# A change to a kernel

A Trainium2 kernel in raw Bass. Each change is traced through the code before it is run; then its result is given, and at the end why.

## The inputs

From the reference program:

~~~python
kernel_name = 'mk_adj_resnorm_d4_adj_64_8d98d6'
~~~

The reference program's inputs, by name, type and shape:

~~~text
x: float32 [16, 1024, 64]
adj: int32 [16, 1024, 1024]
L0_gnn_W: float32 [64, 64]
L0_gnn_a: float32 [128]
L1_gnn_W: float32 [64, 64]
L1_gnn_a: float32 [128, 1]
L1_gnn_bias: float32 [1, 64]
L2_gnn_Wq: float32 [64, 512]
L2_gnn_bq: float32 [512]
L2_gnn_Wk: float32 [64, 512]
L2_gnn_bk: float32 [512]
L2_gnn_Wv: float32 [64, 512]
L2_gnn_bv: float32 [512]
L2_gnn_edge_bias: float32 [5, 8]
L2_gnn_Wp: float32 [512, 64]
L2_gnn_bp: float32 [64]
L3_gnn_lin_w: float32 [64, 64]
L3_gnn_lin_b: float32 [64]
L3_gnn_W_w: float32 [64, 128]
L3_gnn_a: float32 [64, 1]
~~~

## The kernel

This version passes the check below. Parts that the changes do not touch are left out, as marked.

~~~python
from contextlib import ExitStack
import concourse.bass as bass
from concourse import mybir
F32 = mybir.dt.float32
F32R = mybir.dt.float32r
BF16 = mybir.dt.bfloat16
I32 = mybir.dt.int32
ALU = mybir.AluOpType
ACT = mybir.ActivationFunctionType
AX = mybir.AxisListType
P = 128
B, N, F = 16, 1024, 64
NT = N // P
H, HP = 8, 4
TYPES = 5
HALF = N // 2
MASKED = -9.0e15
CODE = 2.0 ** -100
ALPHA = (0.2, 0.1, 0.2)
GAIN = tuple((1.0 - a) / a for a in ALPHA)
EPS = 1e-5
L2_0 = 2 * NT
L3_0 = L2_0 + H * NT
TILES = L3_0 + NT
STEPS2 = HP * NT
PVS = NT // 2 * 2 + STEPS2 + NT
GROUPS = NT * 16
ACT_UNITS = ((2, 3), (3,))
KEEP = (36, 42, 32)
SIDE = {name: n for n, name in enumerate((
    ("column", 0), ("values", 0), ("values", 1), ("q", 0), ("q", 1), ("beta", 0), ("u3", 0),
                                          ("values", 3), ("column", 3)))}
def extra_use(s):
    pair, t = divmod(s, NT)
    if t == 2 and pair:
        return ("heads", pair - 1)
    if pair + 1 < HP:
        return {3: ("q", 2 * pair + 2), 4: ("q", 2 * pair + 3), 5: ("vw", pair + 1)}.get(t)
    return None
def transposer_uses():
    uses = []
    for layer in range(2):
        uses += [("column", 1)] if layer else []
        uses += [("tile", layer * NT + t) for t in range(NT)]
        uses += [("out", layer), ("xT", layer)]
    uses += [("vw", 0)]
    for s in range(STEPS2):
        if extra_use(s):
            uses.append(extra_use(s))
        uses += [("tile", L2_0 + 2 * s), ("tile", L2_0 + 2 * s + 1)]
    uses += [("heads", HP - 1), ("xT", 2), ("v3", 0)]
    uses += [("tile", L3_0 + t) for t in range(NT)]
    uses += [("out", 3)]
    return {name: n for n, name in enumerate(uses)}
def build(nc, x, xT, adj, W0, W0T, a0T, W1, W1T, a1T, bias1, WqT, bq, WkT, bk, WvT, bv, edge_bias, Wp, bp,
          lin_w, lin_wT, lin_b, W_wT, a3, out):
    TU = transposer_uses()
    USES = len(TU)
    with ExitStack() as ctx:
        def sb(name, shape, dt=F32):
            return ctx.enter_context(nc.sbuf_tensor(name, shape, dt))
        def sem(name):
            return ctx.enter_context(nc.semaphore(name))
        psum = ctx.enter_context(nc.psum_tensor("psum", [P, 8, HALF], F32))
        def banks(first):
            return psum[:, first:first + 2, :].rearrange("p a b -> p (a b)")
        score = [banks(0), banks(2)]
        turn = banks(4)
        outT = banks(6)
        adj_in = sb("adj_in", [P, 2, N], I32)
        mask_next = sb("mask_next", [P, NT, N], BF16)
        mask = sb("mask", [P, NT, N], BF16)
        no_edge = sb("no_edge", [P, N], BF16)
        work = sb("work", [P, 20, N])
# ... lines 75 to 81 left out
        vw = sb("vw", [P, 2, NT, P])
# ... lines 83 to 88 left out
        zb = sb("zb", [P, NT, F])
# ... lines 90 to 104 left out
        WS = sb("WS", [F, 2, F + 1])
        WD = sb("WD", [F, 2, P])
# ... lines 107 to 109 left out
        delta = sb("delta", [P, TYPES, H])
# ... lines 111 to 123 left out
        G = sb("G", [F + 1, 2, 2, F])
# ... lines 125 to 134 left out
        probs = [work[:, i, :] for i in range(4)]
        probsT = [work[:, 4 + i, :] for i in range(4)]
        ring = [[work[:, 8 + 4 * s + i, :] for i in range(4)] for s in range(3)]
        ring.append([work[:, i, :] for i in (2, 3, 6, 7)])
        v3 = vw[:, 0, :, :].rearrange("p a b -> p (a b)")
        s_load = sem("s_load")
        s_const = sem("s_const")
        s_setup_mm = sem("s_setup_mm")
        s_setup = sem("s_setup")
# ... lines 144 to 147 left out
        s_xin_free = sem("s_xin_free")
        s_adj = [sem(f"s_adj{i}") for i in range(2)]
        s_adj_free = sem("s_adj_free")
# ... lines 151 to 159 left out
        s_leaky = sem("s_leaky")
        s_probs = sem("s_probs")
        s_turned = sem("s_turned")
        s_turn_free = sem("s_turn_free")
        s_hi = sem("s_hi")
        s_pv = sem("s_pv")
        s_out_copied = sem("s_out_copied")
# ... lines 167 to 181 left out
        SETUP = 18
        HIS = 3 + H + 1
        FROM_ONE = (s_turn_free, s_turned, s_probs, s_pv, s_ring_free, s_store)
        ONE = 1
        def in_sbuf(eng, g, name):
            eng.wait_ge(s_turn_free, ONE + g * USES + TU[name] + 1)
        def side_in_sbuf(eng, g, name):
            by_dve = (("column", 0), ("q", 0), ("q", 1), ("column", 3))
            mine = [n for n in SIDE if (n in by_dve) == (name in by_dve)]
            eng.wait_ge(s_side_dve if name in by_dve else s_side_act, g * len(mine) + mine.index(name) + 1)
        def side_filled(eng, g, name):
            eng.wait_ge(s_side, g * len(SIDE) + SIDE[name] + 1)
        block = ctx.enter_context(nc.Block())
        def rows(ap):
            return ap.rearrange("(t p) f -> p t f", p=P)
        loads = []
        @block.sync
        def _(sp):
            def load(dst, src):
                loads.append(1)
                with nc.allow_non_contiguous_dma(reason="small constants"):
                    sp.dma_start(dst, src).then_inc(s_load, 16)
            def load_x(g):
                sp.dma_start(x_in[:], x[bass.ds(g, 1)].rearrange("a (t p) f -> p (a t) f", p=P)).then_inc(s_xin, 16)
                sp.dma_start(xT_in[:], xT[bass.ds(g, 1)].rearrange("a f n -> f (a n)")).then_inc(s_xin, 16)
            def load_adj(g, before):
                for t in range(NT):
                    if before is not None or t >= 2:
                        sp.wait_ge(s_adj_free, (0 if before is None else before * NT + NT) + t - 1)
                    sp.dma_start(adj_in[:, t % 2, :],
                                 adj[bass.ds(g, 1), t * P:(t + 1) * P, :].rearrange("a p j -> p (a j)")).then_inc(s_adj[t % 2], 16)
            def store(g):
                sp.wait_ge(s_xn, g * 8 + 8)
                sp.dma_start(out[bass.ds(g, 1)].rearrange("a (t p) f -> p (a t) f", p=P), yout[:]).then_inc(s_store, 16)
            load(WS[:, 0, 0:F], W0)
            load(WS[:, 1, 0:F], W1)
# ... lines 218 to 236 left out
            load(bp_b[:], bp.partition_broadcast(P))
            load(eb[:], edge_bias.partition_broadcast(P))
            load_x(0)
            load_adj(0, None)
            with sp.Fori(0, B - 1) as g:
                sp.wait_ge(s_xin_free, g + 1)
                load_x(g + 1)
                load_adj(g + 1, g)
                store(g)
            sp.wait_ge(s_xin_free, B)
            load_x(B - 1)
            store(B - 1)
            sp.wait_ge(s_store, ONE + 16 * B)
        LOADED = 16 * len(loads)
        @block.tensor
        def _(pe):
            def fill(g, name):
                pe.wait_ge(s_turn_free, ONE + g * USES + TU[name])
            def filled(ins):
                ins.then_inc(s_turned, 1)
            pe.wait_ge(s_load, LOADED)
# ... lines 258 to 263 left out
            for s in range(2):
                mm = pe.matmul(psum[0:F + 1, 4, s * F:(s + 1) * F], lin_s, WwT_s[:, s, :], start=True, stop=True)
            mm.then_inc(s_setup_mm, 1)
            pe.wait_ge(s_setup, SETUP)
            pe.wait_ge(s_const, 6)
            def slot_free(g, n):
                if n < 2:
                    if n:
                        pe.wait_ge(s_probs, ONE + g * TILES)
                elif n < L3_0 + 2:
                    pe.wait_ge(s_leaky, g * L3_0 + n - 1)
                else:
                    pe.wait_ge(s_probs, ONE + g * TILES + n - 1)
            def scores(g, n):
                slot = score[n % 2]
                if n < L2_0:
                    t, parts = n % NT, ((row0[:], q_hi[:, 0, 0, :]),)
                else:
                    s, h = divmod(n - L2_0, 2)
                    pair, t = divmod(s, NT)
                    rows_ = slice(t * P, (t + 1) * P)
                    parts = ((q_hi[:, pair % 2, h, rows_], x_split[:]), (q_lo[:, pair % 2, h, rows_], x_split[:]))
                    if t == 0:
                        (in_sbuf if pair else side_in_sbuf)(pe, g, ("q", 2 * pair + h))
                slot_free(g, n)
                if n < NT:
                    pe.wait_ge(s_mask, g * NT + n + 1)
                for c in range(2):
                    cols = slice(c * HALF, (c + 1) * HALF)
                    pe.matmul(slot[:, cols], ident_b[:], mask[:, t, cols], start=True, stop=False)
                for k, (left, right) in enumerate(parts):
                    for c in range(2):
                        cols = slice(c * HALF, (c + 1) * HALF)
                        mm = pe.matmul(slot[:, cols], left, right[:, cols], start=False, stop=(k == len(parts) - 1))
                mm.then_inc(s_scores, 1)
            def turn_tile(g, n):
                fill(g, ("tile", n))
                pe.wait_ge(s_probs, ONE + g * TILES + n + 1)
                src = probs[n % 4] if n < L3_0 else probs[n % 2]
                for j in range(NT):
                    mm = pe.transpose(turn[:, j * P:(j + 1) * P], src[:, j * P:(j + 1) * P], ident[:])
                filled(mm)
            def pv_single(g, t, n, last):
                in_sbuf(pe, g, ("tile", n))
                src = probsT[n % 4] if n < L3_0 else probsT[n % 2]
                value = values[0 if n < NT else 1 if n < L2_0 else 3]
                for j in range(NT):
                    half = slice(F * (j % 2), F * (j % 2) + F)
                    mm = pe.matmul(outT[half, t * P:(t + 1) * P], value[:, j, :], src[:, j * P:(j + 1) * P],
                                   start=(j < 2), stop=(j >= NT - 2))
                if last:
                    mm.then_inc(s_pv, 1)
            def pv_pair(g, s, part):
                pair, t = divmod(s, NT)
                n = L2_0 + 2 * s
                if part == 0:
                    if t == 0:
                        in_sbuf(pe, g, ("vw", pair))
                        pe.wait_ge(s_out_copied, g * 14 + 4 + 2 * pair)
                    if s == 0:
                        side_in_sbuf(pe, g, ("beta", 0))
                    in_sbuf(pe, g, ("tile", n + 1))
                for j in range(part * NT // 2, (part + 1) * NT // 2):
                    for h in range(2):
                        mm = pe.matmul(outT[F * h:F * h + F, t * P:(t + 1) * P], vw[:, pair % 2, j, F * h:F * h + F],
                                       probsT[(n + h) % 4][:, j * P:(j + 1) * P], start=(j == 0), stop=(j == NT - 1))
                if part == 1:
                    mm.then_inc(s_pv, 1)
            def turn_out(g, name, copied):
                fill(g, name)
                for t in range(NT):
                    if t % (NT // 2) == 0:
                        pe.wait_ge(s_out_copied, g * 14 + 2 * copied - 1 + t // (NT // 2))
                    mm = pe.transpose(turn[:, t * P:(t + 1) * P], heads_T[:, t * P:(t + 1) * P], ident[:])
                filled(mm)
            def turn_x(g, layer):
                free = pe.to_reg(ONE + g * USES + TU[("xT", layer)])
                for t in range(NT):
                    if t % (NT // 2) == 0:
                        normed = pe.to_reg(g * 8 + 2 * layer + t // (NT // 2) + 1)
                        pe.wait_ge(s_setup, SETUP)
                        if t == 0:
                            pe.wait_ge(s_turn_free, free)
                        pe.wait_ge(s_xn, normed)
                    if layer == 1:
                        mm = pe.transpose(turn[:, t * P:(t + 1) * P], xdup[:, t, :, :].rearrange("p a b -> p (a b)"),
                                          ident[:])
                    else:
                        mm = pe.transpose(turn[0:F, t * P:(t + 1) * P], xdup[:, t, 0, :], ident[:])
                filled(mm)
                keep_clock(g, None, 6)
            def keep_clock(g, n, count):
                if n is not None:
                    slot_free(g, n)
                for i in range(count):
                    pe.matmul(score[0][:, 0:HALF], ident_b[:], mask[:, 0, 0:HALF], start=True, stop=True)
            def side(ins):
                ins.then_inc(s_side, 1)
            def from_xT(dst, weights, src=xTa):
                for c in range(2):
                    mm = pe.matmul(dst[:, c * HALF:(c + 1) * HALF], weights, src[:, c * HALF:(c + 1) * HALF],
                                   start=True, stop=True)
                return mm
            def A_of(h):
                return Aq[:, h, :, :].rearrange("p a b -> p (a b)")
            def G_of(s):
                return G[:, s, :, :].rearrange("p a b -> p (a b)")
            def make_vw(g, pair):
                fill(g, ("vw", pair))
                for j in range(NT):
                    mm = pe.matmul(turn[:, j * P:(j + 1) * P], xTa[:, j * P:(j + 1) * P],
                                   Cv[:, 2 * pair:2 * pair + 2, :].rearrange("p a b -> p (a b)"), start=True, stop=True)
                filled(mm)
# ... lines 377 to 390 left out
            def column0(g):
                pe.wait_ge(s_xin, g * 32 + 32)
                side(from_xT(score[0], WD[:, 0, :], xT_in[:]))
            def first_scores(g, n):
                if n == 0:
                    side_in_sbuf(pe, g, ("values", 0))
                scores(g, n)
# ... lines 398 to 415 left out
            with pe.Fori(0, B) as g:
# ... lines 417 to 446 left out
                for s in range(STEPS2):
                    pair, t = divmod(s, NT)
                    n = L2_0 + 2 * s
                    more = s + 1 < STEPS2
                    extra = extra_use(s)
                    late = s >= 2 and t != 1
                    if more:
                        scores(g, n + 2)
                    if extra:
# ... lines 456 to 459 left out
                            filled(from_xT(turn, A_of(extra[1])))
                        else:
                            make_vw(g, extra[1])
                    if late:
                        pv_pair(g, s - 2, 1)
                    if not extra:
                        turn_tile(g, n)
                        if more:
                            scores(g, n + 3)
                    if s:
                        pv_pair(g, s - 1, 0)
                        if t == 0:
                            pv_pair(g, s - 1, 1)
                    if extra:
                        turn_tile(g, n)
                        if more:
                            scores(g, n + 3)
                    turn_tile(g, n + 1)
                pv_pair(g, STEPS2 - 2, 1)
                pv_pair(g, STEPS2 - 1, 0)
                pv_pair(g, STEPS2 - 1, 1)
                turn_out(g, ("heads", HP - 1), 2 + HP)
                keep_clock(g, L3_0, KEEP[2])
                turn_x(g, 2)
                in_sbuf(pe, g, ("xT", 2))
                fill(g, ("v3", 0))
                filled(from_xT(turn, G_of(1)))
                pe.wait_ge(s_leaky, g * L3_0 + L3_0 - 1)
                side(from_xT(score[0], G_of(0)))
                make_values(g, 3)
# ... lines 490 to 492 left out
                for T in range(NT + 1):
# ... lines 494 to 502 left out
                    for kk in range(16):
# ... lines 504 to 530 left out
                        if T == NT - 1 and kk == 9:
                            pe.wait_ge(s_probs, g * TILES + TILES)
                            column0(g + 1)
                        if T == NT - 1 and kk == 15:
# ... lines 535 to 538 left out
        def _(act):
            def filled(g, name):
                act.wait_ge(s_turned, ONE + g * USES + TU[name] + 1)
            act.wait_ge(s_const, 6)
            act.activation(warm[:], ident[0:1, 0:1], ACT.Exp)
            def relu_part(g, n):
                layer, bias = (0, sbias[:, n % NT:n % NT + 1]) if n < NT else (1, sbias[:, n % NT:n % NT + 1])
                if n >= L2_0:
                    s, h = divmod(n - L2_0, 2)
                    pair, t = divmod(s, NT)
                    layer, bias = 2, beta4[:, t, 2 * pair + h:2 * pair + h + 1]
                if n >= 4:
                    act.wait_ge(s_turned, ONE + g * USES + TU[("tile", n - 4)] + 1)
                elif not isinstance(g, int):
                    act.wait_ge(s_turned, ONE + g * USES + TU[("tile", TILES - (1 if n else 2))] + 1 - USES)
                act.wait_ge(s_scores, g * L3_0 + n + 1)
                act.activation(probs[n % 4], score[n % 2], ACT.Relu, bias=bias, scale=GAIN[layer]).then_inc(s_relu, 1)
            def exps(g, n):
                if n < L3_0:
                    act.wait_ge(s_leaky, g * L3_0 + n + 1)
                    if n < L2_0:
                        total = rowsum[:, 0, n % NT:n % NT + 1]
# ... lines 561 to 564 left out
                    act.activation(probs[n % 4], probs[n % 4], ACT.Exp, bias=least[:, n % 4:n % 4 + 1], scale=-1.0,
                                   accum_out=total).then_inc(s_probs, 1)
                else:
                    t = n - L3_0
# ... lines 569 to 572 left out
            def copy_out(g, k, pv, parts=(0, 1)):
                if 3 <= k < 6 and 0 in parts:
                    act.wait_ge(s_acc, g * HP + k - 1)
                act.wait_ge(s_pv, ONE + g * PVS + pv)
                for c in parts:
                    cols = slice(c * HALF, (c + 1) * HALF)
                    act.activation(heads_T[:, cols], outT[:, cols], ACT.Copy).then_inc(s_out_copied, 1)
            def exp0(g, k):
                act.wait_ge(s_min0, g * 3 + k + 1)
                act.activation(zb[:], zb[:], ACT.Exp).then_inc(s_exp0, 1)
            def x_turned(g, layer):
                filled(g, ("xT", layer))
                ins = act.activation(xTa[0:F, :], turn[0:F, :], ACT.Copy)
                if layer == 1:
                    ins.then_inc(s_xTa, 1)
                    act.activation(x_split[:], turn, ACT.Copy).then_inc(s_hi, 1)
                else:
                    ins.then_inc(s_turn_free, 1)
            def q_high(g, h):
                if h < 2:
                    side_filled(act, g, ("q", h))
                else:
                    filled(g, ("q", h))
                act.activation(q_hi[:, h // 2 % 2, h % 2, :], score[h] if h < 2 else turn, ACT.Copy).then_inc(s_hi, 1)
            def column_high(g, layer):
                if layer == 1:
                    filled(g, ("column", 1))
                else:
                    side_filled(act, g, ("column", layer))
                act.activation(q_hi[:, 0, 0, :], {0: score[0], 1: turn, 3: outT}[layer], ACT.Copy).then_inc(s_hi, 1)
            def vw_copy(g, pair):
                filled(g, ("vw", pair))
                act.activation(vw[:, pair % 2, :, :].rearrange("p a b -> p (a b)"), turn, ACT.Copy)\
                   .then_inc(s_turn_free, 1)
            def values_copy(g, layer):
                side_filled(act, g, ("values", layer))
                blocks = score[layer].rearrange("p (j c) -> p j c", c=P)
                act.activation(values[layer], blocks[:, :, 0:F], ACT.Copy)
                act.activation(sbias[:].unsqueeze(2), blocks[:, :, F:F + 1], ACT.Copy, scale=GAIN[layer])\
                   .then_inc(s_side_act, 1)
                side_in_sbuf(act, g, ("values", layer))
            def first_relus(g, layer):
                relu_part(g, layer * NT)
                relu_part(g, layer * NT + 1)
            def step01(g, n0, s):
                a = n0 + 2 * s
                more = s + 1 < NT // 2
                exps(g, a)
                if more:
                    relu_part(g, a + 2)
                exps(g, a + 1)
                if more:
                    relu_part(g, a + 3)
# ... lines 626 to 629 left out
            with act.Fori(0, B) as g:
# ... lines 631 to 652 left out
                for s in range(STEPS2):
# ... lines 654 to 665 left out
                    if more:
                        relu_part(g, n + 3)
                    if t == 0 and pair:
                        copy_out(g, 1 + pair, NT + s)
                copy_out(g, 1 + HP, NT + STEPS2)
                x_turned(g, 2)
                filled(g, ("v3", 0))
                act.activation(v3, turn, ACT.Copy, scale=mag[:, 0:1]).then_inc(s_turn_free, 1)
                side_filled(act, g, ("u3", 0))
                src = score[0].rearrange("p (a b) -> p a b", b=32)
# ... lines 676 to 682 left out
                for T in range(NT + 1):
                    for kk in range(16):
                        if T < NT:
                            G_ = T * 16 + kk
                            act.wait_ge(s_ring_free, ONE + g * GROUPS + max(G_ - 3, 0))
                            if G_ == 3:
                                act.wait_ge(s_pv, ONE + g * PVS + NT + STEPS2)
                            if G_ == 2:
                                column_high(g, 3)
                            if T == NT - 1 and kk == 13:
# ... lines 693 to 710 left out
        def _(dve):
            chain = [0, 0]
            def link(ins):
                chain[0] += 1
                ins.then_inc(s_vec, 1)
                dve.wait_ge(s_vec, chain[1] + chain[0])
            def filled(g, name):
                dve.wait_ge(s_turned, ONE + g * USES + TU[name] + 1)
            setup_count = [0]
            def done(ins):
                setup_count[0] += 1
                ins.then_inc(s_setup, 1)
# ... lines 723 to 753 left out
            SETUP_STEPS = chain[0]
            dve.wait_ge(s_setup, SETUP)
            for t in range(NT):
                codes = mask_next[:, t, :]
                dve.wait_ge(s_adj[t % 2], (t // 2 + 1) * 16)
                dve.tensor_scalar(codes, adj_in[:, t % 2, :], float(TYPES - 1), CODE, ALU.min, ALU.mult)
                dve.tensor_scalar(no_edge[:], adj_in[:, t % 2, :], 0.0, MASKED, ALU.is_le, ALU.mult)\
                   .then_inc(s_adj_free, 1)
                dve.wait_ge(s_adj_free, t + 1)
                dve.tensor_tensor(codes, codes, no_edge[:], ALU.add).then_inc(s_first_mask, 1)
                dve.wait_ge(s_first_mask, t + 1)
            dve.sem_inc(s_mask_next, 1)
            TYPED = 2 * STEPS2 * (2 + 2 * (TYPES - 2))
            typed_base = [0, 0]
            def typed(ins):
                typed_base[1] += 1
                ins.then_inc(s_typed, 1)
                now = dve.to_reg(typed_base[0] + typed_base[1])
                dve.wait_ge(s_setup, SETUP)
                dve.wait_ge(s_typed, now)
            def leaky(g, n, flagged):
                layer = 0 if n < NT else 1 if n < L2_0 else 2
                if not flagged:
                    ready = dve.to_reg(g * L3_0 + n + 1)
                    dve.wait_ge(s_setup, SETUP)
                    dve.wait_ge(s_relu, ready)
                    dve.tensor_tensor_reduce(probs[n % 4], score[n % 2], probs[n % 4], -ALPHA[layer], 3.0e38, ALU.add,
                                             ALU.min, least[:, n % 4:n % 4 + 1]).then_inc(s_leaky, 1)
                    return
                s, h = divmod(n - L2_0, 2)
                pair, t = divmod(s, NT)
                head = 2 * pair + h
                scaled, part = work[:, 8, :], work[:, 9, :]
                ready = dve.to_reg(g * L3_0 + n + 1)
                dve.wait_ge(s_setup, SETUP)
                dve.wait_ge(s_relu, ready)
                typed(dve.tensor_scalar(scaled, score[n % 2], GAIN[2], beta4[:, t, head:head + 1], ALU.mult, ALU.add))
                for k in range(2, TYPES):
                    typed(dve.tensor_scalar(part, mask[:, t, :], k * CODE, delta[:, k, head:head + 1], ALU.is_equal,
                                            ALU.mult))
                    typed(dve.tensor_tensor(scaled, scaled, part, ALU.add))
                typed(dve.scalar_tensor_tensor(out=part, in0=scaled, scalar=ALPHA[2], in1=scaled, op0=ALU.mult,
                                               op1=ALU.max))
                dve.tensor_tensor_reduce(probs[n % 4], part, part, -0.5 / GAIN[2], 3.0e38, ALU.add, ALU.min,
                                         least[:, n % 4:n % 4 + 1]).then_inc(s_leaky, 1)
            def copy_tile(g, n):
                k = n % 4 if n < L3_0 else n % 2
                if n < L3_0:
                    dve.wait_ge(s_pv, ONE + g * PVS + max(n // 2 - 1, 0))
                else:
                    dve.wait_ge(s_pv, ONE + g * PVS + NT + STEPS2 + max(n - L3_0 - 1, 0))
                filled(g, ("tile", n))
                dve.tensor_copy(probsT[k], turn).then_inc(s_turn_free, 1)
            def pair_out(g, pair):
                link(dve.reciprocal(rinv[:], rowsum[:, pair % 2, :]))
                if pair:
                    dve.wait_ge(s_acc, g * HP + pair + 1)
                filled(g, ("heads", pair))
                dve.tensor_tensor(z2.rearrange("p t h f -> p (t h) f"),
                                  turn.rearrange("p (t f) -> p t f", f=F),
                                  rinv[:].unsqueeze(2).to_broadcast([P, 2 * NT, F]), ALU.mult).then_inc(s_turn_free, 1)
            def single_out(g, layer):
                link(dve.reciprocal(rinv[:, 0:NT], rowsum[:, 1 if layer == 3 else 0, 0:NT]))
                filled(g, ("out", layer))
                dve.tensor_reduce(za[:], turn.rearrange("p (t h f) -> p t f h", h=2, f=F), AX.X, ALU.add)\
                   .then_inc(s_turn_free, 1)
                in_sbuf(dve, g, ("out", layer))
                link(dve.tensor_tensor(za[:], za[:], rinv[:, 0:NT].unsqueeze(2).to_broadcast([P, NT, F]), ALU.mult))
# ... lines 822 to 860 left out
            def q_low(g, h):
                dve.wait_ge(s_hi, g * HIS + 3 + h + 1)
                src = score[h] if h < 2 else turn
                dve.tensor_tensor(q_lo[:, h // 2 % 2, h % 2, :], src, q_hi[:, h // 2 % 2, h % 2, :].bitcast(F32),
                                  ALU.subtract).then_inc(s_side_dve if h < 2 else s_turn_free, 1)
            def column_low(g, src, k, read):
                dve.wait_ge(s_hi, g * HIS + k)
                low = q_hi[F:P, 0, 0, :]
                dve.tensor_tensor(low, src[F:P, :], low.bitcast(F32), ALU.subtract).then_inc(read, 1)
            def layer2(g, flagged):
                q_low(g, 0)
# ... lines 872 to 874 left out
                for s in range(STEPS2):
# ... lines 876 to 882 left out
                        leaky(g, n + 2, flagged)
                    if extra and extra[0] == "q":
                        q_low(g, extra[1])
                    copy_tile(g, n)
                    if more and not extra:
                        leaky(g, n + 3, flagged)
                    copy_tile(g, n + 1)
                    if more and extra:
                        leaky(g, n + 3, flagged)
                pair_out(g, HP - 1)
            def half_step(g, n, s):
                if s + 1 < NT // 2:
                    leaky(g, n + 2, False)
                copy_tile(g, n)
            CHAIN = 3 * 4 + 1 + 4 * 3 + HP + 2 + NT
            def next_mask(t):
                dve.tensor_reduce(top_codes[:, t:t + 1], mask_next[:, t, :], AX.X, ALU.max)
                dve.tensor_copy(mask[:, t, :], mask_next[:, t, :]).then_inc(s_mask, 1)
            dve.wait_ge(s_mask_next, 1)
            for t in range(NT):
# ... lines 903 to 908 left out
            with dve.Fori(0, B) as g:
# ... lines 910 to 943 left out
                in_sbuf(dve, g, ("heads", HP - 1))
                dve.wait_ge(s_acc, g * HP + HP)
                for k in range(2):
                    link(dve.tensor_tensor(acc[:], acc[:], z2[:, :, k, :], ALU.add))
                norm(g, 2, acc[:])
                side_in_sbuf(dve, g, ("u3", 0))
                for T in range(NT + 1):
                    for kk in range(16):
                        if T < NT:
                            G_ = T * 16 + kk
                            dve.wait_ge(s_ring_free, ONE + g * GROUPS + max(G_ - 3, 0))
                            if G_ == 3:
                                dve.wait_ge(s_pv, ONE + g * PVS + NT + STEPS2)
                            if G_ == 3:
                                column_low(g, outT, HIS, s_side_dve)
                            for q in [q for q in range(4) if q not in ACT_UNITS[kk % 2]]:
# ... lines 960 to 962 left out
                        if T and kk == 3:
                            n = L3_0 + T - 1
                            dve.wait_ge(s_ring_free, ONE + g * GROUPS + T * 16)
                            link(dve.tensor_reduce(top3_max[:], score[n % 2], AX.X, ALU.max))
                            dve.tensor_scalar(top3[:, n % 2:n % 2 + 1], top3_max[:], -1.0, None, ALU.mult)\
# ... lines 968 to 982 left out
        def _(pool):
# ... lines 984 to 999 left out
            def convert(k, base, t):
                arrived = pool.to_reg((k * (NT // 2) + t // 2 + 1) * 16)
                before = pool.to_reg(base + 2 * t) if t else None
                pool.wait_ge(s_setup, SETUP)
                pool.wait_ge(s_adj[t % 2], arrived)
                if t:
                    pool.wait_ge(s_pool, before)
                pool.tensor_scalar(mask_next[:, t, :], adj_in[:, t % 2, :], float(TYPES - 1), CODE, ALU.min, ALU.mult)\
                    .then_inc(s_pool, 1)
                pool.tensor_scalar(no_edge[:], adj_in[:, t % 2, :], 0.0, MASKED, ALU.is_le, ALU.mult)\
                    .then_inc(s_adj_free, 1)
                pool.wait_ge(s_adj_free, k * NT + t + 1)
                pool.tensor_tensor(mask_next[:, t, :], mask_next[:, t, :], no_edge[:], ALU.add).then_inc(
                    s_mask_next if t == NT - 1 else s_pool, 1)
            def largest(g):
                at = pool.to_reg(g + 1)
                pool.wait_ge(s_setup, SETUP)
                pool.wait_ge(s_top, at)
                pool.partition_all_reduce(top_code[:, 1:2], top_code[:, 0:1], P, bass.bass_isa.ReduceOp.max)\
                    .then_inc(s_top_all, 1)
                pool.wait_ge(s_setup, SETUP)
                pool.wait_ge(s_top_all, at)
                pool.tensor_scalar(flag[:], top_code[:, 1:2], 0.0, 1.0 / CODE, ALU.max, ALU.mult)\
                    .then_inc(s_flag, 1)
            def inverse_deviation(g, layer):
                pool.wait_ge(s_var, g * 4 + layer + 1)
                pool.tensor_tensor(rstd[:], rstd[:], neg_half[:], ALU.pow).then_inc(s_rstd, 1)
            CONV = 2 * NT - 1
            def add_pair(g, pair):
                for k in range(2):
                    if k == 0:
                        in_sbuf(pool, g, ("heads", pair))
                        pool.wait_ge(s_acc, g * HP + pair + 1)
                    else:
                        pool.wait_ge(s_accA, g * (HP - 1) + pair + 1)
                    pool.tensor_tensor(acc[:], acc[:], z2[:, :, k, :], ALU.add).then_inc(
                        s_accA if k == 0 else s_acc, 1)
            def graph(g, more):
# ... lines 1038 to 1043 left out
                for pair in range(HP):
                    if more:
                        if pair == 0:
                            pool.wait_ge(s_setup, SETUP)
                            pool.wait_ge(s_mask, g * NT + NT)
                        for t in (2 * pair, 2 * pair + 1):
                            convert(g + 1, g * CONV + 3, t)
                    if pair + 1 < HP:
                        add_pair(g, pair)
# ... lines 1053 to 1058 left out
_INS = ['x', 'xT', 'adj', 'W0', 'W0T', 'a0T', 'W1', 'W1T', 'a1T', 'bias1', 'WqT', 'bq', 'WkT', 'bk', 'WvT', 'bv',
        'edge_bias', 'Wp', 'bp', 'lin_w', 'lin_wT', 'lin_b', 'W_wT', 'a3']
def kernel(x, adj, L0_gnn_W, L0_gnn_a, L1_gnn_W, L1_gnn_a, L1_gnn_bias, L2_gnn_Wq, L2_gnn_bq, L2_gnn_Wk, L2_gnn_bk,
# ... lines 1062 to 1066 left out
    def t(a):
        return np.ascontiguousarray(np.asarray(a).T)
# ... lines 1069 to 1078 left out
    for name in _INS:
        a = np.ascontiguousarray(data[name])
        arrays[f"in_{name}"] = a
        args.append(nc.dram_tensor(f"in_{name}", a.shape, mybir.dt.from_np(a.dtype), kind="ExternalInput").ap())
    args.append(nc.dram_tensor("out", (B, N, F), F32, kind="ExternalOutput").ap())
# ... lines 1084 to 1087 left out
~~~

## The check

Each version is built for the chip and then run in the instruction-level simulator with its race detector on. The run must end, and the outputs must be finite and agree with the reference within bounds. A version can fail by a data race, a semaphore race, a deadlock, NaN or inf, wrong values, a read of memory that it has not written, or a refusal by the build. The simulator fills memory that was never written with NaN and refuses most reads of bytes that still belong to an earlier tile.

## Change 1, to the kernel above

~~~diff
--- before.py
+++ after.py
@@ -23,7 +23,11 @@
 L3_0 = L2_0 + H * NT
 TILES = L3_0 + NT
 STEPS2 = HP * NT
-PVS = NT // 2 * 2 + STEPS2 + NT
+QUADS = STEPS2 // 2
+MOVED = QUADS - 1
+LAG = 2
+PV2 = NT // 2 * 2
+PVS = PV2 + QUADS + NT
 GROUPS = NT * 16
 ACT_UNITS = ((2, 3), (3,))
 KEEP = (36, 42, 32)
@@ -32,11 +36,18 @@
                                           ("values", 3), ("column", 3)))}
 def extra_use(s):
     pair, t = divmod(s, NT)
-    if t == 2 and pair:
+    if t == 6 and pair:
         return ("heads", pair - 1)
     if pair + 1 < HP:
         return {3: ("q", 2 * pair + 2), 4: ("q", 2 * pair + 3), 5: ("vw", pair + 1)}.get(t)
     return None
+def in_quad(n):
+    s, h = divmod(n - L2_0, 2)
+    k, half = divmod(s, 2)
+    return k, half, h, k < MOVED
+def moved_before(k):
+    return len(range(k % 4, k, 4))
+MOVES = tuple(len(range(r, MOVED, 4)) for r in range(4))
 def transposer_uses():
     uses = []
     for layer in range(2):
@@ -47,7 +58,7 @@
     for s in range(STEPS2):
         if extra_use(s):
             uses.append(extra_use(s))
-        uses += [("tile", L2_0 + 2 * s), ("tile", L2_0 + 2 * s + 1)]
+        uses += [("tile", n) for n in (L2_0 + 2 * s, L2_0 + 2 * s + 1) if not in_quad(n)[3]]
     uses += [("heads", HP - 1), ("xT", 2), ("v3", 0)]
     uses += [("tile", L3_0 + t) for t in range(NT)]
     uses += [("out", 3)]
@@ -137,6 +148,10 @@
         ring = [[work[:, 8 + 4 * s + i, :] for i in range(4)] for s in range(3)]
         ring.append([work[:, i, :] for i in (2, 3, 6, 7)])
         v3 = vw[:, 0, :, :].rearrange("p a b -> p (a b)")
+        def quad_of(first):
+            return work[:, first:first + 4, :].rearrange("p a b -> p (a b)")
+        blocks = [quad_of(8), quad_of(12)]
+        quadT = [quad_of(4), quad_of(16)]
         s_load = sem("s_load")
         s_const = sem("s_const")
         s_setup_mm = sem("s_setup_mm")
@@ -160,6 +175,8 @@
         s_leaky = sem("s_leaky")
         s_probs = sem("s_probs")
         s_turned = sem("s_turned")
+        s_blocks = sem("s_blocks")
+        s_moved = [sem(f"s_moved{i}") for i in range(4)]
         s_turn_free = sem("s_turn_free")
         s_hi = sem("s_hi")
         s_pv = sem("s_pv")
@@ -204,12 +221,27 @@
             def load_x(g):
                 sp.dma_start(x_in[:], x[bass.ds(g, 1)].rearrange("a (t p) f -> p (a t) f", p=P)).then_inc(s_xin, 16)
                 sp.dma_start(xT_in[:], xT[bass.ds(g, 1)].rearrange("a f n -> f (a n)")).then_inc(s_xin, 16)
-            def load_adj(g, before):
-                for t in range(NT):
+            def load_adj(g, before, tiles):
+                for t in tiles:
                     if before is not None or t >= 2:
                         sp.wait_ge(s_adj_free, (0 if before is None else before * NT + NT) + t - 1)
                     sp.dma_start(adj_in[:, t % 2, :],
                                  adj[bass.ds(g, 1), t * P:(t + 1) * P, :].rearrange("a p j -> p (a j)")).then_inc(s_adj[t % 2], 16)
+            ADJ_AFTER = {2: (2,), 3: (3,), 4: (4,), 8: (5,), 10: (6,), 11: (7,)}
+            def move_quads(g, more):
+                for k in range(MOVED):
+                    sp.wait_ge(s_blocks, g * 4 * MOVED + 4 * k + 4)
+                    if k >= 2:
+                        sp.wait_ge(s_pv, ONE + g * PVS + PV2 + k - 1)
+                    src = blocks[k % 2].rearrange("p (b c x) -> p b c x", c=4, x=P)
+                    dst = quadT[k % 2].rearrange("p (b c x) -> p b c x", c=4, x=P)
+                    for turn_ in range(4):
+                        for a in range(4):
+                            c = (a + turn_) % 4
+                            sp.dma_start(dst[32 * c:32 * c + 32, :, a, :], src[32 * a:32 * a + 32, :, c, :])\
+                              .then_inc(s_moved[k % 4], 16)
+                    if more:
+                        load_adj(g + 1, g, ADJ_AFTER.get(k, ()))
             def store(g):
                 sp.wait_ge(s_xn, g * 8 + 8)
                 sp.dma_start(out[bass.ds(g, 1)].rearrange("a (t p) f -> p (a t) f", p=P), yout[:]).then_inc(s_store, 16)
@@ -237,14 +269,16 @@
             load(bp_b[:], bp.partition_broadcast(P))
             load(eb[:], edge_bias.partition_broadcast(P))
             load_x(0)
-            load_adj(0, None)
+            load_adj(0, None, range(NT))
             with sp.Fori(0, B - 1) as g:
                 sp.wait_ge(s_xin_free, g + 1)
                 load_x(g + 1)
-                load_adj(g + 1, g)
+                load_adj(g + 1, g, (0, 1))
+                move_quads(g, True)
                 store(g)
             sp.wait_ge(s_xin_free, B)
             load_x(B - 1)
+            move_quads(B - 1, False)
             store(B - 1)
             sp.wait_ge(s_store, ONE + 16 * B)
         LOADED = 16 * len(loads)
@@ -313,20 +347,27 @@
                                    start=(j < 2), stop=(j >= NT - 2))
                 if last:
                     mm.then_inc(s_pv, 1)
-            def pv_pair(g, s, part):
-                pair, t = divmod(s, NT)
-                n = L2_0 + 2 * s
+            def pv_quad(g, k, part):
+                pair, tt = divmod(k, 4)
                 if part == 0:
-                    if t == 0:
+                    if tt == 0:
                         in_sbuf(pe, g, ("vw", pair))
-                        pe.wait_ge(s_out_copied, g * 14 + 4 + 2 * pair)
-                    if s == 0:
+                    if tt % 2 == 0:
+                        pe.wait_ge(s_out_copied, g * 14 + 4 + max(2 * pair - (tt == 0), 0))
+                    if k == 0:
                         side_in_sbuf(pe, g, ("beta", 0))
-                    in_sbuf(pe, g, ("tile", n + 1))
+                    if k < MOVED:
+                        pe.wait_ge(s_moved[k % 4], g * (MOVES[k % 4] * 256) + (moved_before(k) + 1) * 256)
+                    else:
+                        in_sbuf(pe, g, ("tile", L2_0 + 4 * k + 3))
+                src = quadT[k % 2].rearrange("p (b a h x) -> p b a h x", a=4, h=2, x=F)
+                cols = slice(2 * tt * P, 2 * tt * P + 2 * P)
                 for j in range(part * NT // 2, (part + 1) * NT // 2):
                     for h in range(2):
-                        mm = pe.matmul(outT[F * h:F * h + F, t * P:(t + 1) * P], vw[:, pair % 2, j, F * h:F * h + F],
-                                       probsT[(n + h) % 4][:, j * P:(j + 1) * P], start=(j == 0), stop=(j == NT - 1))
+                        dst = outT[F * h:F * h + F, cols].rearrange("p (t a i) -> p a t i", t=2, a=4)
+                        mm = pe.matmul(dst, vw[:, pair % 2, j, F * h:F * h + F],
+                                       src[:, j, :, h, :].rearrange("p a (t i) -> p a t i", t=2),
+                                       start=(j == 0), stop=(j == NT - 1))
                 if part == 1:
                     mm.then_inc(s_pv, 1)
             def turn_out(g, name, copied):
@@ -449,7 +490,6 @@
                     n = L2_0 + 2 * s
                     more = s + 1 < STEPS2
                     extra = extra_use(s)
-                    late = s >= 2 and t != 1
                     if more:
                         scores(g, n + 2)
                     if extra:
@@ -460,24 +500,17 @@
                             filled(from_xT(turn, A_of(extra[1])))
                         else:
                             make_vw(g, extra[1])
-                    if late:
-                        pv_pair(g, s - 2, 1)
-                    if not extra:
+                    if s >= 2 * LAG:
+                        pv_quad(g, s // 2 - LAG, s % 2)
+                    if not in_quad(n)[3]:
                         turn_tile(g, n)
-                        if more:
-                            scores(g, n + 3)
-                    if s:
-                        pv_pair(g, s - 1, 0)
-                        if t == 0:
-                            pv_pair(g, s - 1, 1)
-                    if extra:
-                        turn_tile(g, n)
-                        if more:
-                            scores(g, n + 3)
-                    turn_tile(g, n + 1)
-                pv_pair(g, STEPS2 - 2, 1)
-                pv_pair(g, STEPS2 - 1, 0)
-                pv_pair(g, STEPS2 - 1, 1)
+                    if more:
+                        scores(g, n + 3)
+                    if not in_quad(n)[3]:
+                        turn_tile(g, n + 1)
+                for k in range(QUADS - LAG, QUADS):
+                    pv_quad(g, k, 0)
+                    pv_quad(g, k, 1)
                 turn_out(g, ("heads", HP - 1), 2 + HP)
                 keep_clock(g, L3_0, KEEP[2])
                 turn_x(g, 2)
@@ -547,7 +580,9 @@
                     s, h = divmod(n - L2_0, 2)
                     pair, t = divmod(s, NT)
                     layer, bias = 2, beta4[:, t, 2 * pair + h:2 * pair + h + 1]
-                if n >= 4:
+                if n - 4 >= L2_0 and in_quad(n - 4)[3]:
+                    act.wait_ge(s_blocks, g * 4 * MOVED + n - 4 - L2_0 + 1)
+                elif n >= 4:
                     act.wait_ge(s_turned, ONE + g * USES + TU[("tile", n - 4)] + 1)
                 elif not isinstance(g, int):
                     act.wait_ge(s_turned, ONE + g * USES + TU[("tile", TILES - (1 if n else 2))] + 1 - USES)
@@ -666,8 +701,11 @@
                     if more:
                         relu_part(g, n + 3)
                     if t == 0 and pair:
-                        copy_out(g, 1 + pair, NT + s)
-                copy_out(g, 1 + HP, NT + STEPS2)
+                        copy_out(g, 1 + pair, PV2 + 4 * pair - 2, (0,))
+                    if t == 4 and pair:
+                        copy_out(g, 1 + pair, PV2 + 4 * pair, (1,))
+                copy_out(g, 1 + HP, PV2 + QUADS - 2, (0,))
+                copy_out(g, 1 + HP, PV2 + QUADS, (1,))
                 x_turned(g, 2)
                 filled(g, ("v3", 0))
                 act.activation(v3, turn, ACT.Copy, scale=mag[:, 0:1]).then_inc(s_turn_free, 1)
@@ -686,7 +724,7 @@
                             G_ = T * 16 + kk
                             act.wait_ge(s_ring_free, ONE + g * GROUPS + max(G_ - 3, 0))
                             if G_ == 3:
-                                act.wait_ge(s_pv, ONE + g * PVS + NT + STEPS2)
+                                act.wait_ge(s_pv, ONE + g * PVS + PV2 + QUADS)
                             if G_ == 2:
                                 column_high(g, 3)
                             if T == NT - 1 and kk == 13:
@@ -763,7 +801,7 @@
                 dve.tensor_tensor(codes, codes, no_edge[:], ALU.add).then_inc(s_first_mask, 1)
                 dve.wait_ge(s_first_mask, t + 1)
             dve.sem_inc(s_mask_next, 1)
-            TYPED = 2 * STEPS2 * (2 + 2 * (TYPES - 2))
+            TYPED = 2 * STEPS2 * (2 + 2 * 2 * (TYPES - 2))
             typed_base = [0, 0]
             def typed(ins):
                 typed_base[1] += 1
@@ -783,25 +821,42 @@
                 s, h = divmod(n - L2_0, 2)
                 pair, t = divmod(s, NT)
                 head = 2 * pair + h
-                scaled, part = work[:, 8, :], work[:, 9, :]
+                scaled, part = probs[n % 4], zb[:].rearrange("p t f -> p (t f)")
                 ready = dve.to_reg(g * L3_0 + n + 1)
                 dve.wait_ge(s_setup, SETUP)
                 dve.wait_ge(s_relu, ready)
                 typed(dve.tensor_scalar(scaled, score[n % 2], GAIN[2], beta4[:, t, head:head + 1], ALU.mult, ALU.add))
                 for k in range(2, TYPES):
-                    typed(dve.tensor_scalar(part, mask[:, t, :], k * CODE, delta[:, k, head:head + 1], ALU.is_equal,
-                                            ALU.mult))
-                    typed(dve.tensor_tensor(scaled, scaled, part, ALU.add))
-                typed(dve.scalar_tensor_tensor(out=part, in0=scaled, scalar=ALPHA[2], in1=scaled, op0=ALU.mult,
+                    for cols in (slice(0, HALF), slice(HALF, N)):
+                        typed(dve.tensor_scalar(part, mask[:, t, cols], k * CODE, delta[:, k, head:head + 1],
+                                                ALU.is_equal, ALU.mult))
+                        typed(dve.tensor_tensor(scaled[:, cols], scaled[:, cols], part, ALU.add))
+                typed(dve.scalar_tensor_tensor(out=scaled, in0=scaled, scalar=ALPHA[2], in1=scaled, op0=ALU.mult,
                                                op1=ALU.max))
-                dve.tensor_tensor_reduce(probs[n % 4], part, part, -0.5 / GAIN[2], 3.0e38, ALU.add, ALU.min,
+                dve.tensor_tensor_reduce(scaled, scaled, scaled, -0.5 / GAIN[2], 3.0e38, ALU.add, ALU.min,
                                          least[:, n % 4:n % 4 + 1]).then_inc(s_leaky, 1)
+            def turn_tile(g, n):
+                k, half, h, moved = in_quad(n)
+                if moved:
+                    if k >= 2 and half == 0 and h == 0:
+                        dve.wait_ge(s_moved[(k - 2) % 4],
+                                    g * (MOVES[(k - 2) % 4] * 256) + (moved_before(k - 2) + 1) * 256)
+                    dve.wait_ge(s_probs, ONE + g * TILES + n + 1)
+                    dst = blocks[k % 2].rearrange("p (b h t i) -> p b h t i", h=2, t=2, i=32)
+                    dve.transpose(dst[:, :, h, half, :], probs[n % 4].rearrange("p (b j) -> p b j", j=32))\
+                       .then_inc(s_blocks, 1)
+                    return
+                dve.wait_ge(s_pv, ONE + g * PVS + PV2 + k - 1)
+                filled(g, ("tile", n))
+                dst = quadT[k % 2].rearrange("p (b a h t i) -> p b a h t i", a=4, h=2, t=2, i=32)
+                dve.tensor_copy(dst[:, :, :, h, half, :], turn.rearrange("p (b a i) -> p b a i", a=4, i=32))\
+                   .then_inc(s_turn_free, 1)
             def copy_tile(g, n):
                 k = n % 4 if n < L3_0 else n % 2
                 if n < L3_0:
                     dve.wait_ge(s_pv, ONE + g * PVS + max(n // 2 - 1, 0))
                 else:
-                    dve.wait_ge(s_pv, ONE + g * PVS + NT + STEPS2 + max(n - L3_0 - 1, 0))
+                    dve.wait_ge(s_pv, ONE + g * PVS + PV2 + QUADS + max(n - L3_0 - 1, 0))
                 filled(g, ("tile", n))
                 dve.tensor_copy(probsT[k], turn).then_inc(s_turn_free, 1)
             def pair_out(g, pair):
@@ -883,12 +938,10 @@
                         leaky(g, n + 2, flagged)
                     if extra and extra[0] == "q":
                         q_low(g, extra[1])
-                    copy_tile(g, n)
-                    if more and not extra:
+                    turn_tile(g, n)
+                    if more:
                         leaky(g, n + 3, flagged)
-                    copy_tile(g, n + 1)
-                    if more and extra:
-                        leaky(g, n + 3, flagged)
+                    turn_tile(g, n + 1)
                 pair_out(g, HP - 1)
             def half_step(g, n, s):
                 if s + 1 < NT // 2:
@@ -953,7 +1006,7 @@
                             G_ = T * 16 + kk
                             dve.wait_ge(s_ring_free, ONE + g * GROUPS + max(G_ - 3, 0))
                             if G_ == 3:
-                                dve.wait_ge(s_pv, ONE + g * PVS + NT + STEPS2)
+                                dve.wait_ge(s_pv, ONE + g * PVS + PV2 + QUADS)
                             if G_ == 3:
                                 column_low(g, outT, HIS, s_side_dve)
                             for q in [q for q in range(4) if q not in ACT_UNITS[kk % 2]]:
@@ -1046,7 +1099,7 @@
                         if pair == 0:
                             pool.wait_ge(s_setup, SETUP)
                             pool.wait_ge(s_mask, g * NT + NT)
-                        for t in (2 * pair, 2 * pair + 1):
+                        for t in ((0, 1, 2), (3, 4, 5), (6, 7), ())[pair]:
                             convert(g + 1, g * CONV + 3, t)
                     if pair + 1 < HP:
                         add_pair(g, pair)
~~~

### Trace

1. Hunks in order.
 - Constants: `QUADS` = 16, `MOVED` = 15, `LAG` = 2, `PV2` = 8, `PVS` = 8+16+8 = 32.
 - `extra_use`: "heads" moves from t == 2 to t == 6. `in_quad`, `moved_before` and `MOVES` = (4, 4, 4, 3) are new.
 - `transposer_uses`: layer-2 tiles of quads 0..14 leave the list; the four tiles of quad 15 stay.
 - Views: `blocks` on work 8..11 and 12..15, `quadT` on work 4..7 and 16..19. Semaphores `s_blocks` and four `s_moved`.
 - SP: `load_adj` is split by tile, and `move_quads` issues 16 SBUF-to-SBUF DMAs per quad.
 - PE: `pv_quad` replaces `pv_pair` (outT, banks 6 and 7), with a new step order.
 - ACT: the `relu_part` wait, `copy_out` in two halves, the `s_pv` targets.
 - DVE: the flagged `leaky` works in `probs` and `zb`; `turn_tile` replaces `copy_tile` in layer 2.
 - Pool: converts are spread (0,1,2), (3,4,5), (6,7), ().

2. Does the layout come out right? DVE writes `blocks[32a+jj, b, h, half, ii]` = probs[32a+ii, 32b+jj]; the 32-by-32 block transpose is what the Trainium skill's VectorE page gives. With b = 4b'+c, the DMA `dst[32 * c:32 * c + 32, :, a, :]` from `src[32 * a:..., :, c, :]` puts key 128b'+32c+jj on partition 32c+jj of block b'. `pv_quad` reads (a, t, i) and writes `"p (t a i) -> p a t i"`, that is, output column 128t+32a+i. This matches the old order.

3. Are the PSUM groups sound? Each matmul writes 256 columns: tt = 0, 1 in bank 6, tt = 2, 3 in bank 7. Heads 0 and 1 use partitions 0-63 and 64-127. The skill's PSUM page says a start clears bits over bank × written quadrants, so the two heads do not disturb each other. Quad k+1 starts only after part 1 of quad k in PE order. Closed.

4. Does ACT read outT while PE writes that bank? For pair 1, `copy_out(g, 1 + pair, PV2 + 4 * pair - 2, (0,))` waits for two quads, so bank 6 is finished. Quad 4 (tt = 0) waits `4 + max(2 * 1 - 1, 0)` = 5 on `s_out_copied`; quad 6 waits 6. Layers 0 and 1 give 4, then the halves give 5 and 6. At the end the count is 12, which `turn_out(..., 2 + HP)` asks for with 2*6-1 = 11 and then 12. The counts agree.

5. Can two quads share `s_moved` in flight? Quads 0 and 4 share index 0. Quad 4's DMA waits `s_pv` at PV2+3, so quads 0..2 are done, and PE had waited 256 for quad 0 before that. Totals per graph are 1024 for indices 0..2 and 768 for 3, equal to `MOVES * 256`. The full increments are waited for, as the DMA page demands.

6. Buffer reuse. DVE refills `blocks[k%2]` after `s_moved` of k-2. DMA k refills `quadT[k%2]` after `s_pv` PV2+k-1, that is, quads 0..k-2. For layer 3, ring slots 0..2 cover work 8..19; ACT gets there only past `copy_out(g, 1 + HP, PV2 + QUADS, (1,))`, and DVE past the "heads" turn that depends on it. Quad 0 of a graph follows DVE's transposes, which come after layer 1's output was turned. No open access there.

7. Can SP's adjacency loads block the moves? At k = 2, 3, 4 it loads tiles 2, 3, 4, needing converts 0, 1, 2, all before `add_pair(g, 0)`. At k = 8 tile 5 needs convert 3, after `add_pair` 0, which needs heads 0, turned at s = 14; quad 8's blocks are complete at s = 17. At k = 10, 11 the needed converts 4 and 5 rest on loads at k = 4 and 8. No cycle.

8. Flagged `leaky`: `part` is zb flattened, 8*64 = 512 = HALF columns. Per tile, `typed` is called 1 + 3*2*2 + 1 = 14 times, and `TYPED` per tile is 2+12 = 14. Consistent.

9. First and middle trips of PE against DVE. At s = 4, `pv_quad(0, 0)` waits `s_moved[0]` ≥ 256, which needs `s_blocks` 4, from the tiles of s = 0, 1. DVE made these without PE's turn bank. At s = 14, `pv_quad(5, 0)` needs the tiles of s = 10, 11. PE can run these trips.

10. Last trips, quad 15 (s = 30, 31), the only one through the turn bank. Let n = L2_0+60. PE at s = 30, in order: `scores(g, n + 2)`; the heads 2 extra; `pv_quad(g, s // 2 - LAG, s % 2)` = `pv_quad(g, 13, 0)`; `turn_tile(g, n)`; `scores(g, n + 3)`; `turn_tile(g, n + 1)`. Then s = 31 reaches `pv_quad(g, 13, 1)`. The increment is under `if part == 1: mm.then_inc(s_pv, 1)`, so after s = 30 the quads counted are 0..12, thirteen of them: `s_pv` = ONE + 32g + 8 + 13.

11. DVE at s = 30, tile n: `in_quad(n)` gives k = 15, moved False, and it does `dve.wait_ge(s_pv, ONE + g * PVS + PV2 + k - 1)`, that is ONE + 32g + 8 + 14. It needs quad 13 whole, the last reader of `quadT[1]`. Only after that does it read `turn` and increment `s_turn_free`.

12. Can PE reach quad 13's second part without that increment? PE's `turn_tile(g, n + 1)` at s = 30 starts with `fill(g, ("tile", n))` for its own n+1: `pe.wait_ge(s_turn_free, ONE + g * USES + TU[name])`. In `transposer_uses`, tile n directly precedes tile n+1, so the wait needs tile n to have been freed. Each use is freed by one increment of its consumer, and later uses cannot have been filled. PE therefore stops at `turn_tile(g, n + 1)` of s = 30, before the s = 31 call.

13. Could any other engine break it? `s_pv` in layer 2 is raised by `pv_quad` part 1 on PE alone; tile n of quad 15 is freed by DVE's `turn_tile` alone. SP's k = 14 waits for `s_pv` PV2+13, which stands, so SP moves quad 14 and does not help. DVE waits for 14 quads, PE for DVE. The cycle holds already in g = 0.

14. Is the base of `s_pv` as assumed? The earlier `copy_out(g, 1 + pair, NT + s)` counted 8 from layers 0 and 1 and then one per step, with ONE added by `FROM_ONE`. `PV2` = 8 keeps that base. There is no spare count.

15. Weighing. Parts of layer2, exps and the extra branch are left out, but the cycle lies in printed lines. The legality of the strided DVE transpose output is not settled by the Trainium skill; it is a possible earlier refusal. The wait of step 11 against the fill of step 12 is certain on every schedule, so the run is forecast to stop in graph 0 at layer 2, step 30, with PE waiting on `s_turn_free` and DVE on `s_pv`.

Verdict before the run: it deadlocks (chance of passing: 3 in 100).

### Result

The version deadlocked.

~~~text
DeadlockException: Deadlock detected!
simulate(): machine quiescent with 8 timeline(s) still parked — deadlock:
  Core 0: PE waits for ACT, ACT waits for DVE, DVE waits for PE.
  The program has branches, so an instruction said to be still to come may never run.
  Core 0: PE is stuck at I-2526 (RegisterAlu, just before kernel.py:338): s_turn_free (Sem129) is 35 and must be >= 36. ACT I-4687 (Activation, kernel.py:620) adds 1 on each pass of its loop, and ACT is stuck in that loop at I-5457; 63 more instructions would add to it.
  Core 0: ACT is stuck at I-5457 (Activation, kernel.py:600): s_leaky (Sem121) is 79 and must be >= 80. DVE I-13816 (ISA, kernel.py:818) adds 1 on each pass of its loop, and DVE is stuck in that loop at I-12451; 143 more instructions would add to it.
  Core 0: DVE is stuck at I-12451 (RegisterAlu, just before kernel.py:852): s_pv (Sem131) is 22 and must be >= 23. PE I-938 (Matmult, kernel.py:346) adds 1 on each pass of its loop, and PE is stuck in that loop at I-2526; 31 more instructions would add to it.
  Core 0: SP is stuck at I-13739 (FusedRegOps, just before kernel.py:247): s_xn (Sem137) is 4 and must be >= 8. DVE I-6445 (TensorTensor, kernel.py:913) adds 1 on each pass of its loop, and DVE is stuck in that loop at I-12451; 7 more instructions would add to it.
  Core 0: PL is stuck at I-13669 (TensorTensor, kernel.py:1079): s_var (Sem135) is 2 and must be >= 3. DVE I-6435 (TensorScalarPtr, ke
~~~

## Trying a fix

Steps 10 to 12 found it. Graph 0: DVE's `s_pv` 22 is 1+8+13 and its 23 asks for quad 13; PE's `s_turn_free` 36 is ONE plus index 35, step 30's second tile. Quad 13's second part must precede those turns on PE.

~~~diff
--- before.py
+++ after.py
@@ -501,6 +501,8 @@
                         else:
                             make_vw(g, extra[1])
-                    if s >= 2 * LAG:
+                    if 2 * LAG <= s < STEPS2 - 1:
                         pv_quad(g, s // 2 - LAG, s % 2)
+                    if s == STEPS2 - 2:
+                        pv_quad(g, s // 2 - LAG, 1)
                     if not in_quad(n)[3]:
                         turn_tile(g, n)
~~~

At s = 30 PE now issues both parts of quad 13 before its turns; quad 13's moves need only `s_blocks` from steps 26 and 27 and `s_pv` through quad 11. DVE's 23 is then reached, and step 31 issues no second copy, so `PVS` stays 32. Quads 14 and 15 still follow the loop. What the stop hid is the end of layer 2, layer 3, the reuse of `work` by the ring, later graphs and the final values; their printed waits agree, but some lines are left out. Chance of passing: 80 in 100.

The patched version passed the check.

The run confirms the order on PE, layer 3 and the later graphs in the simulator; no chip ran it. The patch cures the wait and keeps the change, but tile 76's turn now queues behind quad 13's second half. "must precede those turns" is too strong: it had to precede only tile 77's fill. "need only" is false too: SP's queue puts earlier moves and `load_adj` loads ahead.

## Why change 1 failed

The rule is queue order: PE issues its matmuls and passes its waits in program order, so a count that DVE needs to free one use of `turn` must not lie behind PE's wait for that same use to be freed. Before change 1, `late` put `pv_pair(g, s - 2, 1)` ahead of the step's first `turn_tile`, which met `max(n // 2 - 1, 0)` in `copy_tile`. A chip would hang likewise.

The trace in hindsight. The forecast was right, and steps 10 to 12 decided it. Step 13 is confirmed: SP got past the moves and is parked at `s_xn`. The message names ACT as the engine that PE waits for because ACT also raises `s_turn_free`; the missing increment, tile 76's, is DVE's. The result settles step 15's doubt as far as the build and simulator go: the strided transpose output was accepted. Step 14 took the ONE base of `s_pv` from `FROM_ONE`, whose raising lines are left out; the printed count bears it out. Step 6's order of quad 0 after layer 1 leans partly on unprinted lines; the patched version's pass agrees with it.

To carry over. When a change makes a consumer's buffer wait count whole work units that another engine finishes in parts, check at every trip, the last ones included, whether that engine must pass a wait on this same consumer before it issues the last part.
